# A change to a kernel

A Trainium2 kernel in raw Bass. Each change is traced through the code before it is run; then its result is given, and at the end why.

## The inputs

From the reference program:

~~~python
kernel_name = 'mk_gps_d1_gnn_r8_19b7ab'
~~~

The reference program's inputs, by name, type and shape:

~~~text
x: float32 [2500, 256]
src: int32 [42500]
dst: int32 [42500]
edge_attr_18: float32 [42500, 18]
edge_attr_256: float32 [42500, 256]
edge_attr_54: float32 [42500, 54]
L0_gnn_w_f1a: float32 [54, 64]
L0_gnn_w_f1b: float32 [64, 256]
L0_gnn_w_f2a: float32 [18, 64]
L0_gnn_w_f2b: float32 [64, 256]
L0_gnn_c1_wl: float32 [256, 256]
L0_gnn_c1_bl: float32 [256]
L0_gnn_c1_wr: float32 [256, 256]
L0_gnn_c2_wl: float32 [256, 256]
L0_gnn_c2_bl: float32 [256]
L0_gnn_c2_wr: float32 [256, 256]
L0_gnn_lin1_w: float32 [256, 256]
L0_gnn_lin1_b: float32 [256]
L0_gnn_lin2_w: float32 [256, 256]
L0_gnn_lin2_b: float32 [256]
L0_gnn_cat_w: float32 [512, 256]
L0_gnn_cat_b: float32 [256]
L0_gnn_gn_w: float32 [256]
L0_gnn_gn_b: float32 [256]
L0_gnn_gn_ms: float32 [256]
L0_mix_wq: float32 [256, 256]
L0_mix_bq: float32 [256]
L0_mix_wk: float32 [256, 256]
L0_mix_bk: float32 [256]
L0_mix_wv: float32 [256, 256]
L0_mix_bv: float32 [256]
L0_mix_wo: float32 [256, 256]
L0_mix_bo: float32 [256]
L0_ffn_W_gat: float32 [256, 16]
L0_ffn_att_src: float32 [4, 4]
L0_ffn_att_dst: float32 [4, 4]
L0_ffn_b_gat: float32 [16]
L0_ffn_ln_gamma: float32 [16]
L0_ffn_ln_beta: float32 [16]
L0_ffn_W1: float32 [4, 256, 512]
L0_ffn_b1: float32 [4, 512]
L0_ffn_W2: float32 [4, 512, 256]
L0_ffn_b2: float32 [4, 256]
L0_ffn_edge_index: int32 [2, 131072]
~~~

## The kernel

This version passes the check below. Parts that the changes do not touch are left out, as marked.

~~~python
from contextlib import ExitStack
import numpy as np
import concourse.bass as bass
from concourse import mybir
ALU = mybir.AluOpType
ACT = mybir.ActivationFunctionType
F32 = mybir.dt.float32
BF16 = mybir.dt.bfloat16
I32 = mybir.dt.int32
AX = mybir.AxisListType.X
RMAX = bass.bass_isa.ReduceOp.max
P = 128
N = 2500
C = 256
NB = 125
T = N // NB
NW = 500
NC = N // NW
BW = NW // NB
E1 = 42500
CT = 7
CH = P * CT
NCH = 48
# ... lines 24 to 29 stand in the diff
HEADS, NEXP = 4, 4
HE = HEADS * NEXP
TS = HE + HEADS
TD = 2 * HEADS
# ... lines 34 to 39 stand in the diff
CNT = 52
CCOLS = CNT * ROUNDS
# ... lines 42 to 46 left out
class Steps:
    def __init__(self, eng, sem):
        self.eng, self.sem, self.base, self.k = eng, sem, 0, 0
    def did(self, ins):
        ins.then_inc(self.sem, 1)
        self.k += 1
    def settle(self):
        self.eng.wait_ge(self.sem, self.base + self.k)
    def then(self, ins):
        self.did(ins)
        self.settle()
    def restart(self, base):
        self.base, self.k = base, 0
def build(nc, x, src, dst, ea54, ea256, edges, wf1aT, wf1b, wlrT, lin, catw, vecs,
          wkv, bkv, wq, wo, wgat, atts, attd, bgat, lng, lnb,
          w1, b1, w2, b2, out):
    with ExitStack() as ctx:
        def sb(name, shape, dt=F32):
            return ctx.enter_context(nc.sbuf_tensor(name, shape, dt))
        def sem(name):
            return ctx.enter_context(nc.semaphore(name))
        psum = ctx.enter_context(nc.psum_tensor("psum", [P, 8, 512], F32))
        bank = [psum[:, i, :] for i in range(8)]
        xn_d = nc.dram_tensor("xn_rows", [N, C], F32).ap()
# ... lines 71 to 76 stand in the diff
        ones = sb("ones", [P, P])
        iota = sb("iota", [P, P])
        hmask = sb("hmask", [P, P])
        stats = sb("stats", [P, T, 6])
        mv = sb("mv", [P, T, 2])
# ... lines 82 to 87 stand in the diff
        fbias = sb("fbias", [P, 4])
        srt = sb("srt", [P, 8])
        small = sb("small", [P, 2 * NWIN])
        ared = sb("ared", [P, 2 * NWIN])
        cellf = sb("cellf", [P, 8])
        celli = sb("celli", [P, 8], I32)
# ... lines 94 to 105 left out
        LOW = 20856
        low = sb("low", [P, LOW])
        HIGH = 15400
        high = sb("high", [P, HIGH])
        def cut(buf, off, *shape, dt=None):
            n = int(np.prod(shape))
            v = buf[:, off:off + n]
            if dt is not None:
                v = v.bitcast(dt)
                if dt == BF16:
                    shape = shape[:-1] + (shape[-1] * 2,)
            if len(shape) == 1:
                return v
            names = "abcd"[:len(shape)]
            return v.rearrange(f"p ({' '.join(names)}) -> p {' '.join(names)}",
                               **{c: s for c, s in zip(names[1:], shape[1:])})
# ... lines 122 to 124 left out
        mixT = cut(low, o, 2, N); o += 2 * N
# ... lines 126 to 129 left out
        wf = cut(low, o, C); o += C
        assert o <= LOW
        rows_n = cut(low, 0, T, C)
# ... lines 133 to 150 stand in the diff
        gate = [m[:, :, C:2 * C] for m in msgs]
# ... lines 152 to 159 left out
        HT = cut(high, o, 2, N)
        rows2 = cut(high, o, T, C); o += T * C
# ... lines 162 to 168 left out
        tab = cut(high, o, T, 24); o += T * 24
        td = cut(high, o, T, TD); o += T * TD
# ... lines 171 to 181 left out
        V = cut(high, o, G, TS); o += G * TS
# ... lines 183 to 185 left out
        wg = cut(high, o, 2, 24); o += 48
        attb = cut(high, o, 2 * HE); o += 2 * HE
        mx = cut(high, o, 16); o += 16
# ... lines 189 to 194 stand in the diff
        o = GATS
# ... lines 196 to 213 left out
        assert o <= 4096
# ... lines 215 to 221 stand in the diff
        s_vec = sem("vector_steps")
        s_vec2 = sem("vector_steps_second_half")
        s_mark = sem("waits_passed")
        s_act = sem("scalar_steps")
        s_fold = sem("folds_multiplied")
        s_foldc = sem("folds_copied")
        s_st = sem("stats_ready")
        s_sd = sem("deviation_ready")
        s_xn = sem("rows_normalised")
        s_xnd = sem("rows_stored")
        s_tp = sem("rows_transposed")
# ... lines 233 to 249 stand in the diff
        s_dl = sem("destinations_loaded")
        s_dm = sem("windows_measured")
        s_ar = sem("reduced_over_partitions")
# ... lines 253 to 272 left out
        s_ct = sem("cat_taken")
# ... lines 274 to 279 stand in the diff
        s_w1 = [sem(f"expert_weights_loaded{i}") for i in range(2)]
        s_gl = sem("gat_vectors_loaded")
        s_wg = sem("gat_weights_ready")
        s_tt = sem("tables_multiplied")
# ... lines 284 to 289 stand in the diff
        s_z = sem("logits_ready")
# ... lines 291 to 307 left out
        x_v = x.rearrange("(t p) c -> p t c", p=NB)
# ... lines 309 to 311 left out
        def over(v, *shape):
            return v.unsqueeze(len(shape) - 1).broadcast_to(shape)
# ... lines 314 to 320 stand in the diff
            sp.dma_start(high[0:64, 0:54], wf1aT).then_inc(s_w[0], 16)
            sp.dma_start(high[0:64, 64:64 + C], wf1b).then_inc(s_w[0], 16)
            sp.dma_start(cols[:, 0:2 * CMU], vecs).then_inc(s_w[0], 16)
            sp.dma_start(b1c[:, :], b1).then_inc(s_w[0], 16)
            sp.dma_start(wkv_s, wkv.rearrange("(k p) n -> p k n", p=P)).then_inc(s_w[1], 16)
            sp.dma_start(bkv_s, bkv.partition_broadcast(P)).then_inc(s_w[1], 16)
# ... lines 327 to 350 left out
            sp.dma_start(esrc, edges[0].rearrange("(p c) -> p c", p=P)).then_inc(s_el, 16)
            sp.dma_start(edst, edges[1].rearrange("(p c) -> p c", p=P)).then_inc(s_el, 16)
# ... lines 353 to 359 stand in the diff
            for i, v in enumerate((bgat, lng, lnb)):
                sp.dma_start(bgb[:, HE * i:HE * i + HE], v.partition_broadcast(P)).then_inc(s_gl, 16)
# ... lines 362 to 367 stand in the diff
            sp.dma_start(last[:, 0:TS], tsrc_d[N - 1, :].partition_broadcast(P)).then_inc(s_last, 16)
# ... lines 369 to 382 left out
        def _(pool):
# ... lines 384 to 394 left out
            with pool.Fori(0, npass) as p:
                with pool.Fori(0, NCH // DEPTH) as i:
                    for j in range(DEPTH):
                        pool.wait_ge(s_idx[j], (p * (NCH // DEPTH) + i) * 16 + 16)
                        pool.sem_inc(s_mark, 1)
                        for t in range(CT):
                            pool.indirect_dma_start(
                                gath[j][:, t, :], None, xn_d,
                                bass.IndirectOffsetOnAxis(ap=srci[:, j, t:t + 1], axis=0)).then_inc(s_gath[j], 16)
# ... lines 404 to 410 stand in the diff
                pool.wait_ge(s_ki, r + 1)
                pool.sem_inc(s_mark, 1)
                for t in range(G):
                    pool.indirect_dma_start(GA[:, t, :], None, tsrc_d,
                                            bass.IndirectOffsetOnAxis(ap=sI[:, t:t + 1], axis=0)).then_inc(s_gg, 16)
                    pool.indirect_dma_start(GB[:, t, :], None, tdst_d,
                                            bass.IndirectOffsetOnAxis(ap=dG[:, t:t + 1], axis=0)).then_inc(s_gg, 16)
# ... lines 418 to 422 left out
        def _(pe):
# ... lines 424 to 432 left out
            for b in range(2):
                for mm in range(2):
                    for k in range(2):
                        ins = pe.matmul(bank[5][:, 2 * b + mm:2 * b + mm + 1], linw[:, b, k, P * mm:P * mm + P],
# ... lines 437 to 495 stand in the diff
                pe.wait_ge(s_feat[j % 2], use * 16)
# ... lines 497 to 538 left out
            with pe.Fori(0, NC) as n:
# ... lines 540 to 551 left out
                for mm in range(2):
                    pe.wait_ge(s_ct, n * 2 + (mm + 1))
                    for k in range(4):
# ... lines 555 to 576 stand in the diff
            pe.matmul(bank[7][0:RB, 0:RB], zeros[:, 0:RB], zeros[:, 0:RB], start=True, stop=True,
# ... lines 578 to 618 left out
        def _(act):
            act.sem_inc(s_linf, 2)
            act.sem_inc(s_lin, 4)
            act.sem_inc(s_scat, DEPTH)
            act.sem_inc(s_wcp, 2)
            act.sem_inc(s_acc, 2)
            act.sem_inc(s_wt, 2)
            act.sem_inc(s_sc, 2)
            act.sem_inc(s_cs, 1)
            act.sem_inc(s_yt, 2)
            act.sem_inc(s_y, 2)
            act.sem_inc(s_h2, 4)
# ... lines 631 to 640 stand in the diff
            act.wait_ge(s_fold, 3)
# ... lines 642 to 671 stand in the diff
                with act.Fori(0, NWIN // 2) as i:
                    for w in range(2):
# ... lines 674 to 676 left out
                        act.copy(wsum[w], bank[w]).then_inc(s_wcp, 1)
            act.wait_ge(s_scat, npass * NCH + DEPTH)
            with act.Fori(0, NC) as n:
                act.wait_ge(s_cp, n * 2 + 2)
                for u in range(4):
                    act.wait_ge(s_de, n * 4 + (u + 1))
                    act.activation(L[:, u, :], bank[u][:, 0:NW], ACT.Identity,
                                   bias=fbias[:, u:u + 1]).then_inc(s_da, 1)
# ... lines 685 to 691 stand in the diff
                               accum_out=col(CVAR, mm)).then_inc(s_gs, 1)
# ... lines 693 to 700 stand in the diff
            for e in range(NEXP):
                with act.Fori(0, NC) as n:
                    r = n + e * NC
                    for h in range(2):
                        act.wait_ge(s_y, r * 2 + (h + 1))
                        for mm in range(HM):
                            act.wait_ge(s_h1, r * 8 + (h * 4 + mm + 1))
                            act.activation(hid[h][:, mm, :], bank[mm][:, 0:HALF],
                                           ACT.Gelu, bias=b1c[:, e * HM + mm:e * HM + mm + 1]).then_inc(s_h2, 1)
# ... lines 710 to 716 left out
            act.activation(es[0:NB], es[0:NB], ACT.Exp).then_inc(s_ez, 1)
            act.activation(el[0:NB], el[0:NB], ACT.Exp).then_inc(s_ez, 1)
            act.wait_ge(s_a1, 2)
            act.activation(sd[0:NB, :], sc[0:NB, :, 0], ACT.Sqrt, bias=epsc[0:NB, :]).then_inc(s_ez, 1)
            act.wait_ge(s_a1, 3)
            act.activation(gg[0:NB], gg[0:NB], ACT.Exp).then_inc(s_ez, 1)
        @block.vector
        def _(dve):
# ... lines 725 to 730 stand in the diff
            for g in range(4):
# ... lines 732 to 736 left out
            st.then(dve.tensor_copy(drel[:, :, :], drel[:, :, :].bitcast(I32)))
            st.did(dve.tensor_reduce(small[:, 0:NWIN], drel_w, AX, ALU.min))
# ... lines 739 to 760 stand in the diff
            st.did(TT(drel_w, drel_w, over(ared[:, 0:NWIN], P, NWIN, 2 * CT), ALU.add))
            st.then(TT(small[:, 0:NWIN], ared[:, NWIN:2 * NWIN], ared[:, 0:NWIN], ALU.add))
            st.then(dve.tensor_reduce(cellf[:, 0:1], small[:, 0:NWIN], AX, ALU.max))
# ... lines 764 to 766 left out
            st.did(TS1(basef[:, :], ared[0:1, 0:NWIN], -1.0, None, ALU.mult))
            st.settle()
            dve.tensor_copy(basei[:, :], basef[:, :]).then_inc(s_base, 1)
# ... lines 770 to 786 stand in the diff
            dve.wait_ge(s_kvs, T)
            st.settle()
            for c in range(2):
                st.did(TT(kvbd[:, c, 0, :], bank[6 + c][:, 0:P], hmask[:, :], ALU.mult))
                ins = TS1(kvbd[:, c, 1, :], hmask[:, :], bank[6 + c][:, P:P + 1], None, ALU.mult)
# ... lines 792 to 813 stand in the diff
            halves = (slice(0, 4), slice(4, CT))
            banks = (psum[:, 2:4, :].rearrange("p b (t c) -> p (b t) c", c=C),
                     psum[:, 4:6, :].rearrange("p b (t c) -> p (b t) c", c=C)[:, 0:CT - 4, :])
# ... lines 817 to 857 left out
            v0 = npass * 2 + v0
# ... lines 859 to 874 left out
            dve.wait_ge(s_ar, 2)
# ... lines 876 to 878 left out
            st.then(TS1(cellf[:, 1:3], cellf[:, 1:3], MAGIC, None, ALU.add))
            st.then(TS1(cellf[:, 1:3], cellf[:, 1:3], -MAGIC, 1.0, ALU.add, ALU.max))
            st.then(dve.tensor_copy(celli[:, 1:3], cellf[:, 1:3]))
            dve.sem_inc(s_mark, 1)
            srem = dve.value_load(celli[0:1, 1:2], min_val=1, max_val=EC // 8 - SORTS * NC)
            v0 = v0 + st.k
            def sort_step(s):
                st.did(dve.max(srt[:, :], ekey))
                st.settle()
                dve.sem_inc(s_mark, 1)
                st.did(dve.match_replace(ekey, srt[:, :], ekey, 0.0))
                st.then(dve.tensor_copy(kbuf[:, bass.ds(s * 8, 8)], srt[:, :]))
                dve.sem_inc(s_mark, 1)
            with dve.Fori(0, NC) as n:
                st.restart(n * (3 * SORTS) + v0)
                for u in range(4):
                    dve.wait_ge(s_da, n * 4 + (u + 5))
                    STT(L[:, u, :], L[:, u, :], 0.1, L[:, u, :], ALU.mult, ALU.max).then_inc(s_dL, 1)
# ... lines 897 to 911 stand in the diff
            dve.wait_ge(s_gq, 1)
# ... lines 913 to 951 stand in the diff
            def indices(r):
                st.then(TS1(kI, kbuf[:, bass.ds(r * G, G)], -1.0, None, ALU.add))
# ... lines 954 to 958 left out
                dve.sem_inc(s_ki, 1) if False else None
# ... lines 960 to 991 left out
            v0 = st.k
# ... lines 993 to 1007 left out
            v0 = v0 + ROUNDS * per
# ... lines 1009 to 1013 left out
            v0 = rem * per + v0
# ... lines 1015 to 1116 left out
    out = nc.dram_tensor("out_rows", (N, C), F32, kind="ExternalOutput").ap()
# ... lines 1118 to 1120 left out
~~~

## The check

Each version is built for the chip and then run in the instruction-level simulator with its race detector on. The run must end, and the outputs must be finite and agree with the reference within bounds. A version can fail by a data race, a semaphore race, a deadlock, NaN or inf, wrong values, a read of memory that it has not written, or a refusal by the build. The simulator fills memory that was never written with NaN and refuses most reads of bytes that still belong to an earlier tile.

## Change 1, to the kernel above

~~~diff
--- before.py
+++ after.py
@@ -24,6 +24,7 @@
 WIN = 128
 NWIN = NCH // 2
 DEPTH = 3
+KV = 4
 BODY = 12
 E2 = 131072
 EC = E2 // P
@@ -34,6 +35,7 @@
 G = 6
 HG = 3
 ROUNDS = NC * NEXP
+SAFE = 16.0
 SORTS = 4
 KCAP = EC + 8
 RB = 50
@@ -71,6 +73,7 @@
         tsrc_d = nc.dram_tensor("source_rows", [N, TS], F32).ap()
         tdst_d = nc.dram_tensor("dest_rows", [N, TD], F32).ap()
         agg_d = nc.dram_tensor("counts", [RB, RB], F32).ap()
+        smax_d = nc.dram_tensor("segment_maxima", [N, HEADS], F32).ap()
         x_rows = sb("x_rows", [P, T, C])
         xT = sb("xT", [P, 2, N])
         ident = sb("ident", [P, P])
@@ -82,6 +85,8 @@
         sd = sb("sd", [P, T])
         rs = sb("rs", [P, T])
         epsc = sb("epsc", [P, 1])
+        tinyc = sb("tinyc", [P, 1])
+        gsum = sb("gsum", [P, 2, NC])
         NCOL = 14
         cols = sb("cols", [P, 2 * NCOL])
         b1c = sb("b1c", [P, NEXP * HM])
@@ -133,18 +138,24 @@
         m = T * C
         wkv_s = cut(low, m, 2, 512); m += 1024
         bkv_s = cut(low, m, 512); m += 512
-        kraw = cut(low, m, 2, C); m += 512
-        kexp = cut(low, m, 2, C); m += 512
-        vrow = cut(low, m, 2, 2, P + 1); m += 4 * (P + 1)
+        kraw = cut(low, m, KV, C); m += KV * C
+        kexp = cut(low, m, KV, C); m += KV * C
+        vrow = cut(low, m, KV, 2, P + 1); m += KV * 2 * (P + 1)
         kvbd = cut(low, m, 2, 2, P); m += 512
         assert m <= 4 * HTW
         m = 0
         qraw = cut(low, m, 2, NW); m += 2 * NW
+        qrel = cut(low, m, 2, NW); m += 2 * NW
         qexp = cut(low, m, 2, NW); m += 2 * NW
         nrm = cut(low, m, 2, NW); m += 2 * NW
         att = cut(low, m, 2, NW); m += 2 * NW
         assert m <= T * C
         Y = cut(low, 0, T, NEXP, C)
+        smt = cut(low, 0, N, HEADS)
+        smf = cut(low, 0, N * HEADS)
+        smr = cut(low, N * HEADS, N * HEADS)
+        smo = cut(low, N * HEADS, N)
+        niota = cut(low, N * HEADS + N, N)
         o = 0
         msgs = [cut(high, o + i * CT * 2 * C, CT, 2 * C) for i in range(DEPTH)]; o += DEPTH * CT * 2 * C
         gath = [m[:, :, 0:C] for m in msgs]
@@ -189,6 +200,14 @@
         mall = cut(high, o, 16); o += 16
         GATS = o
         o = 4096
+        ssrc = cut(high, o, EC, dt=I32); o += EC
+        sdst = cut(high, o, EC, dt=I32); o += EC
+        sidx = cut(high, o, 1, dt=I32); o += 1
+        sdf = cut(high, o, 1); o += 1
+        srow = cut(high, o, TS); o += TS
+        srel = cut(high, o, HEADS); o += HEADS
+        smx = cut(high, o, T, HEADS); o += T * HEADS
+        o = 4096
         hid = [cut(high, o + i * HM * HALF, HM, HALF) for i in range(2)]; o += 2 * HM * HALF
         outer = [cut(high, o + i * HG * T * TS, HG, T, TS) for i in range(2)]; o += 2 * HG * T * TS
         assert o <= 4096 + T * C, o
@@ -215,7 +234,7 @@
         def col(i, mm):
             return cols[:, 2 * i + mm:2 * i + mm + 1]
         (CBL1, CBL2, CLB1, CLB2, CCAT, CGW, CGB, CGM, CBQ, CBO, CMU, CA, CBB, CVAR) = range(NCOL)
-        s_x = sem("x_loaded")
+        s_x = [sem(f"x_loaded{g}") for g in range(NC)]
         s_w = [sem(f"weights_loaded{i}") for i in range(3)]
         s_cst = sem("constants_made")
         s_pool = sem("pool_steps")
@@ -233,17 +252,16 @@
         s_tc = sem("transposes_copied")
         s_kv = sem("kv_multiplied")
         s_kvu = sem("kv_taken")
-        s_km = sem("k_clipped")
+        s_km = sem("k_biased")
         s_ke = sem("k_exponent")
         s_pk = sem("k_feature_ready")
         s_kvs = sem("kv_summed")
         s_bd = sem("kv_masked")
         s_q = sem("q_multiplied")
-        s_qr = sem("q_taken")
-        s_qm = sem("q_clipped")
         s_qe = sem("q_exponent")
         s_pq = sem("q_feature_ready")
         s_qn = sem("attention_multiplied")
+        s_nr = sem("normaliser_taken")
         s_at = sem("attention_normalised")
         s_wo = sem("mix_multiplied")
         s_mix = sem("mix_taken")
@@ -274,6 +292,8 @@
         s_gs = sem("graphnorm_squares")
         s_gv = sem("graphnorm_steps")
         s_gq = sem("graphnorm_root")
+        s_gn = sem("graphnorm_applied")
+        s_gc = sem("graphnorm_coefficients")
         s_yT = sem("sum_by_feature_ready")
         s_yb = sem("sum_transposed")
         s_x1 = sem("sum_rows_ready")
@@ -284,6 +304,15 @@
         s_tm = sem("logits_reduced")
         s_tb = sem("tables_ready")
         s_ts = sem("tables_stored")
+        s_wide = sem("span_compared")
+        s_se = sem("slow_edges_loaded")
+        s_sv = sem("slow_vector_steps")
+        s_si = sem("slow_sources_ready")
+        s_sg = sem("slow_sources_gathered")
+        s_sm = sem("slow_maxima_by_partition")
+        s_sr = sem("slow_maxima_reduced")
+        s_sd2 = sem("slow_maxima_stored")
+        s_sl = sem("slow_maxima_loaded")
         s_last = sem("last_source_loaded")
         s_ki = sem("round_indices_ready")
         s_gg = sem("round_gathered")
@@ -314,7 +343,7 @@
         @block.sync
         def _(sp):
             for g in range(NC):
-                sp.dma_start(x_rows[0:NB, BW * g:BW * g + BW, :], x_v[:, BW * g:BW * g + BW, :]).then_inc(s_x, 16)
+                sp.dma_start(x_rows[0:NB, BW * g:BW * g + BW, :], x_v[:, BW * g:BW * g + BW, :]).then_inc(s_x[g], 16)
             sp.dma_start(drel[:, :, :].bitcast(I32), dst.rearrange("c p t -> p c t")).then_inc(s_dl, 16)
             sp.dma_start(wlr, wlrT.rearrange("w (k p) n -> p w k n", p=P)).then_inc(s_w[0], 16)
             sp.dma_start(linw, lin.rearrange("b (k p) n -> p b k n", p=P)).then_inc(s_w[0], 16)
@@ -353,7 +382,7 @@
             for e in range(2):
                 sp.dma_start(W1s[e], w1[e].rearrange("(k p) n -> p k n", p=P)).then_inc(s_w1[e], 16)
                 sp.dma_start(W2s[e], w2[e].rearrange("(k p) n -> p k n", p=P)).then_inc(s_w1[e], 16)
-            sp.wait_ge(s_yT, 1)
+            sp.wait_ge(s_yT, NC)
             sp.dma_start(wg[:, :, 0:HE], wgat.rearrange("(k p) n -> p k n", p=P)).then_inc(s_gl, 16)
             sp.dma_start(attb[:, 0:HE], atts.partition_broadcast(P)).then_inc(s_gl, 16)
             sp.dma_start(attb[:, HE:2 * HE], attd.partition_broadcast(P)).then_inc(s_gl, 16)
@@ -362,6 +391,15 @@
             sp.dma_start(b2b, b2.rearrange("e c -> (e c)").partition_broadcast(P)).then_inc(s_gl, 16)
             sp.wait_ge(s_tb, 1)
             sp.dma_start(tsrc_d.rearrange("(t p) c -> p t c", p=NB), tab[0:NB, :, 0:TS]).then_inc(s_ts, 16)
+            sp.wait_ge(s_wide, 1)
+            wide = sp.value_load(celli[0:1, 3:4], min_val=0, max_val=1)
+            with sp.If(wide):
+                sp.dma_start(ssrc, edges[0].rearrange("(p c) -> p c", p=P)).then_inc(s_se, 16)
+                sp.dma_start(sdst, edges[1].rearrange("(p c) -> p c", p=P)).then_inc(s_se, 16)
+                sp.wait_ge(s_sr, 1)
+                sp.dma_start(smax_d.rearrange("n h -> (n h)").unsqueeze(0), smr[0:1, :]).then_inc(s_sd2, 16)
+                sp.wait_ge(s_sd2, 16)
+                sp.dma_start(smx[0:NB], smax_d.rearrange("(t p) h -> p t h", p=NB)).then_inc(s_sl, 16)
             sp.wait_ge(s_tb, 2)
             sp.dma_start(tdst_d.rearrange("(t p) c -> p t c", p=NB), td[0:NB]).then_inc(s_ts, 16)
             sp.wait_ge(s_ts, 32)
@@ -404,7 +442,18 @@
             pool.wait_ge(s_dm, 2)
             pool.partition_all_reduce(ared[:, 0:1], small[:, 0:1], P, RMAX).then_inc(s_ar, 1)
             pool.wait_ge(s_tm, 1)
-            pool.partition_all_reduce(mall[0:NB, 0:4], mx[0:NB, 0:4], NB, RMAX).then_inc(s_ar, 1)
+            pool.partition_all_reduce(mall[:, 0:8], mx[:, 0:8], P, RMAX).then_inc(s_ar, 1)
+            pool.wait_ge(s_wide, 1)
+            wide = pool.value_load(celli[0:1, 3:4], min_val=0, max_val=1)
+            with pool.If(wide):
+                pool.wait_ge(s_ts, 16)
+                with pool.Fori(0, EC) as c:
+                    pool.wait_ge(s_si, c + 1)
+                    pool.sem_inc(s_mark, 1)
+                    pool.indirect_dma_start(srow, None, tsrc_d,
+                                            bass.IndirectOffsetOnAxis(ap=sidx, axis=0)).then_inc(s_sg, 16)
+                pool.wait_ge(s_sm, 1)
+                pool.partition_all_reduce(smr, smf, P, RMAX).then_inc(s_sr, 1)
             pool.wait_ge(s_ts, 32)
             rem = pool.value_load(celli[0:1, 2:3], min_val=1, max_val=(EC - G * ROUNDS) // G + 1)
             def gathers(r):
@@ -437,59 +486,69 @@
                                         col(CBL1 + b, k), start=(k == 0), stop=(k == 1))
             ins.then_inc(s_fold, 1)
             pe.wait_ge(s_cst, 1)
-            def turn_rows(rows, ready0, used0):
-                for g in range(NC):
-                    pe.wait_ge(s_xn, ready0 + BW * (g + 1))
-                    for k in range(2):
-                        u = used0 + 2 * g + k
-                        if u >= 4:
-                            pe.wait_ge(s_tc, u - 3)
-                        for b in range(BW):
-                            ins = pe.transpose(bank[u % 4][:, NB * b:NB * b + NB],
-                                               rows[0:NB, BW * g + b, P * k:P * k + P], ident[0:NB, 0:NB])
-                        ins.then_inc(s_tp, 1)
+            def turn_rows(rows, g, ready, used, banks):
+                pe.wait_ge(s_xn, ready + BW * (g + 1))
+                for k in range(2):
+                    u = used + 2 * g + k
+                    if 2 * g + k >= len(banks):
+                        pe.wait_ge(s_tc, u - len(banks) + 1)
+                    for b in range(BW):
+                        ins = pe.transpose(banks[(2 * g + k) % len(banks)][:, NB * b:NB * b + NB],
+                                           rows[0:NB, BW * g + b, P * k:P * k + P], ident[0:NB, 0:NB])
+                    ins.then_inc(s_tp, 1)
             pe.wait_ge(s_foldc, 2)
-            turn_rows(rows_n, 0, 0)
+            for g in range(NC):
+                turn_rows(rows_n, g, 0, 0, bank[0:4])
             pe.wait_ge(s_w[1], 16 * 5)
             def kv_sum(t):
                 pe.wait_ge(s_pk, t + 1)
                 for c in range(2):
-                    ins = pe.matmul(bank[6 + c][:, 0:P + 1], kraw[0:NB, t % 2, P * c:P * c + P],
-                                    vrow[0:NB, t % 2, c, :], start=(t == 0), stop=(t == T - 1))
+                    ins = pe.matmul(bank[6 + c][:, 0:P + 1], kexp[0:NB, t % KV, P * c:P * c + P],
+                                    vrow[0:NB, t % KV, c, :], start=(t == 0), stop=(t == T - 1))
                 ins.then_inc(s_kvs, 1)
+            pe.wait_ge(s_foldc, 3)
             for t in range(T):
-                pe.wait_ge(s_tc, 2 * (t // BW) + 2)
-                if t >= 2:
-                    pe.wait_ge(s_kvu, t - 1)
-                else:
-                    pe.wait_ge(s_foldc, 3)
+                pe.wait_ge(s_tc, 2 * NC if t >= 2 else 2)
+                if t >= KV:
+                    pe.wait_ge(s_kvu, t - KV + 1)
                 for k in range(2):
-                    ins = pe.matmul(bank[4 + t % 2][0:NB, :], xT[:, k, NB * t:NB * t + NB], wkv_s[:, k, :],
+                    ins = pe.matmul(bank[(4, 5, 2, 3)[t % KV]][0:NB, :], xT[:, k, NB * t:NB * t + NB], wkv_s[:, k, :],
                                     start=(k == 0), stop=(k == 1))
                 ins.then_inc(s_kv, 1)
-                if t >= 1:
-                    kv_sum(t - 1)
+                if t >= 2:
+                    kv_sum(t - 2)
+            kv_sum(T - 2)
             kv_sum(T - 1)
-            pe.wait_ge(s_tc, 2 * NC)
-            with pe.Fori(0, NC) as n:
+            def queries(n):
                 for c in range(2):
                     for k in range(2):
                         ins = pe.matmul(bank[c][:, 0:NW], wq_s[:, k, P * c:P * c + P], xT[:, k, bass.ds(n * NW, NW)],
                                         start=(k == 0), stop=(k == 1))
                     ins.then_inc(s_q, 1)
-                pe.wait_ge(s_bd, 1)
+            def attend(n):
                 for c in range(2):
-                    pe.wait_ge(s_pq, n * 2 + c + 1)
+                    pe.wait_ge(s_pq, n * 2 + (c + 1))
+                    pe.wait_ge(s_at, n * 2 + (c + 1))
                     pe.matmul(bank[2 + 2 * c][:, 0:NW], kvbd[:, c, 0, :], qraw[:, c, :], start=True, stop=True)
                     pe.matmul(bank[3 + 2 * c][:, 0:NW], kvbd[:, c, 1, :], qraw[:, c, :],
                               start=True, stop=True).then_inc(s_qn, 1)
-                pe.wait_ge(s_at, n * 2 + 2)
+            def mix(n):
+                pe.wait_ge(s_at, n * 2 + 4)
+                pe.wait_ge(s_mix, n * 2 + 2)
                 for mm in range(2):
                     for k in range(2):
                         ins = pe.matmul(bank[6 + mm][:, 0:NW], wo_s[:, k, P * mm:P * mm + P], att[:, k, :],
                                         start=(k == 0), stop=(k == 1))
                     ins.then_inc(s_wo, 1)
-            pe.wait_ge(s_mix, 2 * NC)
+            queries(0)
+            pe.wait_ge(s_bd, 1)
+            with pe.Fori(0, NC - 1) as n:
+                attend(n)
+                queries(n + 1)
+                mix(n)
+            attend(NC - 1)
+            mix(NC - 1)
+            pe.wait_ge(s_mix, 2 * NC + 2)
             pe.wait_ge(s_base, 1)
             npass = pe.value_load(celli[0:1, 0:1], min_val=1, max_val=N // WIN + 1)
             def filters(q, use, j):
@@ -555,22 +614,33 @@
                         ins = pe.matmul(bank[4 + mm][:, 0:NW], cat[:, k, P * mm:P * mm + P], L[:, k, :],
                                         start=(k == 0), stop=(k == 3))
                     ins.then_inc(s_cp, 1)
-            pe.wait_ge(s_yT, 1)
-            for t in range(T):
-                if t >= 4:
-                    pe.wait_ge(s_x1, t - 3)
-                for k in range(2):
-                    ins = pe.transpose(bank[t % 4][0:NB, P * k:P * k + P], mixT[:, k, NB * t:NB * t + NB], ident[:, :])
-                ins.then_inc(s_yb, 1)
-            pe.wait_ge(s_x1, T)
-            turn_rows(rows2, T, 2 * NC)
-            pe.wait_ge(s_tc, 4 * NC)
-            pe.wait_ge(s_wg, 1)
-            for t in range(T):
-                for k in range(2):
-                    ins = pe.matmul(bank[4][0:NB, 24 * t:24 * t + 24], xT[:, k, NB * t:NB * t + NB], wg[:, k, :],
-                                    start=(k == 0), stop=(k == 1))
-            ins.then_inc(s_tt, 1)
+            def turn_back(g):
+                pe.wait_ge(s_yT, g + 1)
+                for t in range(BW * g, BW * g + BW):
+                    if t >= 4:
+                        pe.wait_ge(s_x1, t - 3)
+                    for k in range(2):
+                        ins = pe.transpose(bank[t % 4][0:NB, P * k:P * k + P], mixT[:, k, NB * t:NB * t + NB],
+                                           ident[:, :])
+                    ins.then_inc(s_yb, 1)
+            def table(g):
+                pe.wait_ge(s_tc, 2 * NC + 2 * g + 2)
+                for t in range(BW * g, BW * g + BW):
+                    for k in range(2):
+                        ins = pe.matmul(bank[4][0:NB, 24 * t:24 * t + 24], xT[:, k, NB * t:NB * t + NB], wg[:, k, :],
+                                        start=(k == 0), stop=(k == 1))
+                return ins
+            pe.wait_ge(s_ct, 2 * NC + 2)
+            turn_back(0)
+            for g in range(1, NC + 1):
+                if g < NC:
+                    turn_back(g)
+                turn_rows(rows2, g - 1, T, 2 * NC, bank[5:8])
+                if g == 2:
+                    pe.wait_ge(s_wg, 1)
+                if g >= 2:
+                    table(g - 2)
+            table(NC - 1).then_inc(s_tt, 1)
             pe.wait_ge(s_zero, 1)
             pe.matmul(bank[6][0:NB, 0:T * TS], zeros[:, 0:NB], zeros[:, 0:T * TS], start=True, stop=True,
                       skip_group_check=True)
@@ -631,10 +701,13 @@
             act.sem_inc(s_da, 4)
             act.sem_inc(s_ct, 2)
             act.sem_inc(s_cp, 2)
-            act.sem_inc(s_qn, 2)
-            def deviation(k):
-                act.wait_ge(s_st, k)
-                act.activation(sd[0:NB, :], mv[0:NB, :, 1], ACT.Sqrt, bias=epsc[0:NB, :]).then_inc(s_sd, 1)
+            act.sem_inc(s_at, 2)
+            act.sem_inc(s_mix, 2)
+            act.sem_inc(s_nr, 2)
+            def deviation(k, g):
+                b = slice(BW * g, BW * g + BW)
+                act.wait_ge(s_st, NC * k + g + 1)
+                act.activation(sd[0:NB, b], mv[0:NB, b, 1], ACT.Sqrt, bias=epsc[0:NB, :]).then_inc(s_sd, 1)
             act.wait_ge(s_fold, 1)
             act.wait_ge(s_fz, 1)
             act.copy(wf[0:54, :], bank[0][0:54, 0:C]).then_inc(s_foldc, 1)
@@ -642,30 +715,48 @@
             for w in range(4):
                 ins = act.copy(fw[:, w, :, :].rearrange("p a b -> p (a b)"), bank[1 + w])
             ins.then_inc(s_foldc, 1)
-            deviation(1)
-            def turned(used0):
-                for g in range(NC):
-                    for k in range(2):
-                        u = used0 + 2 * g + k
-                        act.wait_ge(s_tp, u + 1)
-                        act.copy(xT[:, k, NW * g:NW * g + NW], bank[u % 4][:, 0:NW]).then_inc(s_tc, 1)
-            turned(0)
+            def turned(g, used, banks):
+                for k in range(2):
+                    act.wait_ge(s_tp, used + 2 * g + k + 1)
+                    act.copy(xT[:, k, NW * g:NW * g + NW],
+                             banks[(2 * g + k) % len(banks)][:, 0:NW]).then_inc(s_tc, 1)
+            deviation(0, 0)
+            for g in range(NC):
+                if g + 1 < NC:
+                    deviation(0, g + 1)
+                turned(g, 0, bank[0:4])
             for t in range(T):
                 act.wait_ge(s_km, t + 1)
-                act.activation(kexp[0:NB, t % 2, :], kexp[0:NB, t % 2, :], ACT.Exp).then_inc(s_ke, 1)
+                act.activation(kexp[0:NB, t % KV, :], kraw[0:NB, t % KV, :], ACT.Exp)
+                act.activation(kraw[0:NB, t % KV, :], kraw[0:NB, t % KV, :], ACT.Relu).then_inc(s_ke, 1)
             act.wait_ge(s_xnd, 16 * NC)
-            with act.Fori(0, NC) as n:
-                act.wait_ge(s_qn, n * 2 + 2)
+            def query_parts(n):
                 for c in range(2):
                     act.wait_ge(s_q, n * 2 + (c + 1))
-                    act.activation(qraw[:, c, :], bank[c][:, 0:NW], ACT.Identity, bias=col(CBQ, c)).then_inc(s_qr, 1)
+                    act.wait_ge(s_pq, n * 2 + c)
+                    act.activation(qexp[:, c, :], bank[c][:, 0:NW], ACT.Exp, bias=col(CBQ, c))
+                    act.activation(qrel[:, c, :], bank[c][:, 0:NW], ACT.Relu, bias=col(CBQ, c)).then_inc(s_qe, 1)
+            def normaliser(n):
                 for c in range(2):
-                    act.wait_ge(s_qm, n * 2 + (c + 1))
-                    act.activation(qexp[:, c, :], qexp[:, c, :], ACT.Exp).then_inc(s_qe, 1)
+                    act.wait_ge(s_qn, n * 2 + (c + 1))
+                    act.wait_ge(s_at, n * 2 + (c + 1))
+                    act.activation(nrm[:, c, :], bank[3 + 2 * c][:, 0:NW], ACT.Identity,
+                                   bias=tinyc[:, :]).then_inc(s_nr, 1)
+            def mixed(n):
                 for mm in range(2):
                     act.wait_ge(s_wo, n * 2 + (mm + 1))
                     act.activation(mixT[:, mm, bass.ds(n * NW, NW)], bank[6 + mm][:, 0:NW], ACT.Identity,
                                    bias=col(CBO, mm)).then_inc(s_mix, 1)
+            for c in range(2):
+                act.wait_ge(s_q, c + 1)
+                act.activation(qexp[:, c, :], bank[c][:, 0:NW], ACT.Exp, bias=col(CBQ, c))
+                act.activation(qrel[:, c, :], bank[c][:, 0:NW], ACT.Relu, bias=col(CBQ, c)).then_inc(s_qe, 1)
+            with act.Fori(0, NC - 1) as n:
+                normaliser(n)
+                query_parts(n + 1)
+                mixed(n)
+            normaliser(NC - 1)
+            mixed(NC - 1)
             act.wait_ge(s_base, 1)
             npass = act.value_load(celli[0:1, 0:1], min_val=1, max_val=N // WIN + 1)
             with act.Fori(0, npass) as p:
@@ -685,7 +776,7 @@
                 for mm in range(2):
                     act.wait_ge(s_cp, n * 2 + (mm + 3))
                     act.activation(HT[:, mm, bass.ds(n * NW, NW)], bank[4 + mm][:, 0:NW], ACT.Identity,
-                                   bias=col(CCAT, mm)).then_inc(s_ct, 1)
+                                   bias=col(CCAT, mm), accum_out=gsum[:, mm, bass.ds(n, 1)]).then_inc(s_ct, 1)
             act.wait_ge(s_gv, 1)
             for mm in range(2):
                 act.activation(hT[:, mm, 0:N], HT[:, mm, :], ACT.Square, bias=col(CMU, mm),
@@ -693,8 +784,17 @@
             act.wait_ge(s_gs, 2)
             act.activation(cols[:, 2 * CVAR:2 * CVAR + 2], cols[:, 2 * CVAR:2 * CVAR + 2], ACT.Sqrt,
                            bias=epsc[:, :], scale=1.0 / N).then_inc(s_gq, 1)
-            deviation(2)
-            turned(2 * NC)
+            act.wait_ge(s_gc, 1)
+            for g in range(NC):
+                for mm in range(2):
+                    v = HT[:, mm, NW * g:NW * g + NW]
+                    ins = act.activation(v, v, ACT.Identity, bias=col(CBB, mm), scale=col(CA, mm))
+                ins.then_inc(s_gn, 1)
+            deviation(1, 0)
+            for g in range(NC):
+                if g + 1 < NC:
+                    deviation(1, g + 1)
+                turned(g, 2 * NC, bank[5:8])
             def exponents(r):
                 act.wait_ge(s_z, r + 1)
                 act.activation(ez, z, ACT.Exp).then_inc(s_ez, 1)
@@ -725,6 +825,7 @@
             st = Steps(dve, s_vec)
             TT, TS1, STT = dve.tensor_tensor, dve.tensor_scalar, dve.scalar_tensor_tensor
             st.did(dve.memset(epsc[:, :], EPS))
+            st.did(dve.memset(tinyc[:, :], 1e-6))
             st.did(dve.memset(hmask[:, :], 0.0))
             st.did(dve.memset(vrow[:, :, :, P:P + 1], 1.0))
             st.settle()
@@ -739,22 +840,26 @@
             dve.tensor_reduce(small[:, NWIN:2 * NWIN], drel_w, AX, ALU.max)
             st.settle()
             dve.tensor_scalar(small[:, 0:NWIN], small[:, 0:NWIN], -1.0, None, ALU.mult).then_inc(s_dm, 1)
-            def normalise(rows, out_rows, k):
-                for t in range(T):
-                    if k == 0:
-                        dve.wait_ge(s_x, 16 * (t // BW + 1)) if t % BW == 0 and False else None
+            def measure(rows, g):
+                for t in range(BW * g, BW * g + BW):
                     st.did(dve.bn_stats(stats[0:NB, t, :], rows[0:NB, t, :]))
                 st.settle()
-                for t in range(T):
+                for t in range(BW * g, BW * g + BW):
                     ins = dve.bn_aggr(mv[0:NB, t, :], stats[0:NB, t, :])
                 ins.then_inc(s_st, 1)
-                dve.wait_ge(s_sd, k + 1)
-                st.then(dve.reciprocal(rs[0:NB, :], sd[0:NB, :]))
-                for t in range(T):
+            def normalise(rows, out_rows, k, g):
+                b = slice(BW * g, BW * g + BW)
+                dve.wait_ge(s_sd, NC * k + g + 1)
+                st.then(dve.reciprocal(rs[0:NB, b], sd[0:NB, b]))
+                for t in range(BW * g, BW * g + BW):
                     TS1(out_rows[0:NB, t, :], rows[0:NB, t, :], mv[0:NB, t, 0:1], rs[0:NB, t:t + 1],
                         ALU.subtract, ALU.mult).then_inc(s_xn, 1)
-            dve.wait_ge(s_x, 16 * NC)
-            normalise(x_rows, rows_n, 0)
+            for g in range(NC):
+                dve.wait_ge(s_x[g], 16)
+                measure(x_rows, g)
+                if g:
+                    normalise(x_rows, rows_n, 0, g - 1)
+            normalise(x_rows, rows_n, 0, NC - 1)
             dve.wait_ge(s_fold, 3)
             TT(fbias[:, :], bank[5][:, 0:4], cols[:, 2 * CLB1:2 * CLB1 + 4], ALU.add).then_inc(s_foldc, 1)
             dve.wait_ge(s_ar, 1)
@@ -770,17 +875,16 @@
             dve.wait_ge(s_w[1], 16 * 5)
             def key_map(t):
                 dve.wait_ge(s_ke, t + 1)
-                STT(kraw[0:NB, t % 2, :], kraw[0:NB, t % 2, :], 0.0, kexp[0:NB, t % 2, :],
-                    ALU.max, ALU.add).then_inc(s_pk, 1)
+                STT(kexp[0:NB, t % KV, :], kexp[0:NB, t % KV, :], 1.0, kraw[0:NB, t % KV, :],
+                    ALU.min, ALU.add).then_inc(s_pk, 1)
             for t in range(T):
                 dve.wait_ge(s_kv, t + 1)
-                if t >= 2:
-                    dve.wait_ge(s_kvs, t - 1)
-                st.did(TT(kraw[0:NB, t % 2, :], bank[4 + t % 2][0:NB, 0:C], bkv_s[0:NB, 0:C], ALU.add))
-                TT(vrow[0:NB, t % 2, :, 0:P], bank[4 + t % 2][0:NB, C:2 * C].rearrange("p (c n) -> p c n", c=2),
+                if t >= KV:
+                    dve.wait_ge(s_kvs, t - KV + 1)
+                i = (4, 5, 2, 3)[t % KV]
+                TT(kraw[0:NB, t % KV, :], bank[i][0:NB, 0:C], bkv_s[0:NB, 0:C], ALU.add).then_inc(s_km, 1)
+                TT(vrow[0:NB, t % KV, :, 0:P], bank[i][0:NB, C:2 * C].rearrange("p (c n) -> p c n", c=2),
                    bkv_s[0:NB, C:2 * C].rearrange("p (c n) -> p c n", c=2), ALU.add).then_inc(s_kvu, 1)
-                st.settle()
-                TS1(kexp[0:NB, t % 2, :], kraw[0:NB, t % 2, :], 0.0, None, ALU.min).then_inc(s_km, 1)
                 if t >= 1:
                     key_map(t - 1)
             key_map(T - 1)
@@ -792,22 +896,30 @@
             ins.then_inc(s_bd, 1)
             dve.wait_ge(s_xnd, 16 * NC)
             v0 = st.k
-            with dve.Fori(0, NC) as n:
-                st.restart(n * 4 + v0)
-                for c in range(2):
-                    dve.wait_ge(s_qr, n * 2 + (c + 1))
-                    TS1(qexp[:, c, :], qraw[:, c, :], 0.0, None, ALU.min).then_inc(s_qm, 1)
+            def query_map(n):
                 for c in range(2):
                     dve.wait_ge(s_qe, n * 2 + (c + 1))
-                    STT(qraw[:, c, :], qraw[:, c, :], 0.0, qexp[:, c, :], ALU.max, ALU.add).then_inc(s_pq, 1)
+                    STT(qraw[:, c, :], qexp[:, c, :], 1.0, qrel[:, c, :], ALU.min, ALU.add).then_inc(s_pq, 1)
+            def normalised(n):
+                st.restart(n * 2 + v0)
                 for c in range(2):
-                    dve.wait_ge(s_qn, n * 2 + (c + 3))
-                    st.then(TS1(nrm[:, c, :], bank[3 + 2 * c][:, 0:NW], 1e-6, None, ALU.add))
+                    dve.wait_ge(s_nr, n * 2 + (c + 3))
                     st.then(dve.reciprocal(nrm[:, c, :], nrm[:, c, :]))
+                    dve.wait_ge(s_wo, n * 2)
                     TT(att[:, c, :], bank[2 + 2 * c][:, 0:NW], nrm[:, c, :], ALU.mult).then_inc(s_at, 1)
-            st.restart(v0 + 4 * NC)
+            query_map(0)
+            st.restart(v0)
+            for c in range(2):
+                dve.wait_ge(s_nr, c + 3)
+                st.then(dve.reciprocal(nrm[:, c, :], nrm[:, c, :]))
+                TT(att[:, c, :], bank[2 + 2 * c][:, 0:NW], nrm[:, c, :], ALU.mult).then_inc(s_at, 1)
+            with dve.Fori(1, NC) as n:
+                dve.wait_ge(s_qn, n * 2)
+                query_map(n)
+                normalised(n)
+            st.restart(v0 + 2 * NC)
             npass = dve.value_load(celli[0:1, 0:1], min_val=1, max_val=N // WIN + 1)
-            dve.wait_ge(s_mix, 2 * NC)
+            dve.wait_ge(s_mix, 2 * NC + 2)
             st.then(dve.memset(low[:, 0:4 * HTW], 0.0))
             dve.wait_ge(s_cst, 2)
             v0 = st.base + st.k
@@ -897,15 +1009,9 @@
                 for s in range(SORTS):
                     sort_step(n * SORTS + s)
             v0 = v0 + 3 * SORTS * NC
-            with dve.Fori(0, srem) as s:
-                st.restart(s * 3 + v0)
-                sort_step(s + SORTS * NC)
-            st.restart(srem * 3 + v0)
-            st.settle()
-            dve.sem_inc(s_mark, 1)
-            st = Steps(dve, s_vec2)
+            sk, st = st, Steps(dve, s_vec2)
             dve.wait_ge(s_ct, 2 * NC + 2)
-            st.then(dve.tensor_reduce(cols[:, 2 * CA:2 * CA + 2], HT, AX, ALU.add))
+            st.then(dve.tensor_reduce(cols[:, 2 * CA:2 * CA + 2], gsum[:, :, :], AX, ALU.add))
             STT(cols[:, 2 * CMU:2 * CMU + 2], cols[:, 2 * CA:2 * CA + 2], -1.0 / N, cols[:, 2 * CGM:2 * CGM + 2],
                 ALU.mult, ALU.mult).then_inc(s_gv, 1)
             dve.wait_ge(s_gv, 1)
@@ -913,39 +1019,91 @@
             st.then(dve.reciprocal(cols[:, 2 * CA:2 * CA + 2], cols[:, 2 * CVAR:2 * CVAR + 2]))
             st.then(TT(cols[:, 2 * CA:2 * CA + 2], cols[:, 2 * CA:2 * CA + 2], cols[:, 2 * CGW:2 * CGW + 2], ALU.mult))
             st.then(TT(cols[:, 2 * CBB:2 * CBB + 2], cols[:, 2 * CA:2 * CA + 2], cols[:, 2 * CMU:2 * CMU + 2], ALU.mult))
-            st.then(TT(cols[:, 2 * CBB:2 * CBB + 2], cols[:, 2 * CBB:2 * CBB + 2], cols[:, 2 * CGB:2 * CGB + 2], ALU.add))
-            for mm in range(2):
-                st.did(TS1(HT[:, mm, :], HT[:, mm, :], col(CA, mm), col(CBB, mm), ALU.mult, ALU.add))
-            st.settle()
-            dve.wait_ge(s_mix, 2 * NC)
-            TT(mixT, HT, mixT, ALU.add).then_inc(s_yT, 1)
-            for t in range(T):
-                dve.wait_ge(s_yb, t + 1)
-                TT(x_rows[0:NB, t, :], bank[t % 4][0:NB, 0:C], x_rows[0:NB, t, :], ALU.add).then_inc(s_x1, 1)
-            dve.wait_ge(s_x1, T)
-            dve.wait_ge(s_yT, 1)
-            normalise(x_rows, rows2, 1)
-            dve.wait_ge(s_gl, 16 * 7)
-            for i in range(2):
-                for k in range(2):
-                    st.did(TT(V.rearrange("p a b -> p (a b)")[:, (2 * i + k) * HE:(2 * i + k + 1) * HE], wg[:, k, 0:HE],
-                              attb[:, HE * i:HE * i + HE], ALU.mult))
-            st.settle()
-            for i in range(2):
-                for k in range(2):
-                    ins = dve.tensor_reduce(wg[:, k, HE + 4 * i:HE + 4 * i + 4],
-                                            V.rearrange("p a b -> p (a b)")[:, (2 * i + k) * HE:(2 * i + k + 1) * HE]
-                                            .rearrange("p (h e) -> p h e", h=HEADS), AX, ALU.add)
-            ins.then_inc(s_wg, 1)
+            TT(cols[:, 2 * CBB:2 * CBB + 2], cols[:, 2 * CBB:2 * CBB + 2], cols[:, 2 * CGB:2 * CGB + 2],
+               ALU.add).then_inc(s_gc, 1)
+            for g in range(NC):
+                dve.wait_ge(s_gn, g + 1)
+                v = slice(NW * g, NW * g + NW)
+                TT(mixT[:, :, v], HT[:, :, v], mixT[:, :, v], ALU.add).then_inc(s_yT, 1)
+            def fold_logits():
+                dve.wait_ge(s_gl, 16 * 7)
+                for i in range(2):
+                    for k in range(2):
+                        st.did(TT(V.rearrange("p a b -> p (a b)")[:, (2 * i + k) * HE:(2 * i + k + 1) * HE], wg[:, k, 0:HE],
+                                  attb[:, HE * i:HE * i + HE], ALU.mult))
+                st.settle()
+                for i in range(2):
+                    for k in range(2):
+                        ins = dve.tensor_reduce(wg[:, k, HE + 4 * i:HE + 4 * i + 4],
+                                                V.rearrange("p a b -> p (a b)")[:, (2 * i + k) * HE:(2 * i + k + 1) * HE]
+                                                .rearrange("p (h e) -> p h e", h=HEADS), AX, ALU.add)
+                ins.then_inc(s_wg, 1)
+            for g in range(NC):
+                for t in range(BW * g, BW * g + BW):
+                    dve.wait_ge(s_yb, t + 1)
+                    TT(x_rows[0:NB, t, :], bank[t % 4][0:NB, 0:C], x_rows[0:NB, t, :], ALU.add).then_inc(s_x1, 1)
+                dve.wait_ge(s_x1, BW * (g + 1))
+                measure(x_rows, g)
+                if g == 0:
+                    dve.wait_ge(s_yT, NC)
+                if g:
+                    normalise(x_rows, rows2, 1, g - 1)
+                if g == 1:
+                    fold_logits()
+            normalise(x_rows, rows2, 1, NC - 1)
+            with dve.Fori(0, srem) as s:
+                sk.restart(s * 3 + v0)
+                sort_step(s + SORTS * NC)
+            sk.restart(srem * 3 + v0)
+            sk.settle()
+            dve.sem_inc(s_mark, 1)
             dve.memset(zeros, 0.0).then_inc(s_zero, 1)
             dve.wait_ge(s_tt, 1)
             dve.tensor_copy(tab[0:NB], bank[4][0:NB, 0:24 * T].rearrange("p (t c) -> p t c", t=T)).then_inc(s_tb, 1)
             dve.wait_ge(s_tb, 1)
-            dve.tensor_reduce(mx[0:NB, 0:4], tab[0:NB, :, HE:TS].rearrange("p t h -> p h t"), AX, ALU.max).then_inc(s_tm, 1)
+            st.then(dve.memset(mx, -3e38))
+            st.did(dve.tensor_reduce(mx[0:NB, 0:4], tab[0:NB, :, HE:TS].rearrange("p t h -> p h t"), AX, ALU.max))
+            st.then(dve.tensor_reduce(mx[0:NB, 4:8], tab[0:NB, :, HE:TS].rearrange("p t h -> p h t"), AX, ALU.min))
+            TS1(mx[0:NB, 4:8], mx[0:NB, 4:8], -1.0, None, ALU.mult).then_inc(s_tm, 1)
             st.did(dve.tensor_copy(td[0:NB, :, 0:4], tab[0:NB, :, TS:24]))
             dve.wait_ge(s_ar, 3)
             st.then(TT(td[0:NB, :, 4:8], tab[0:NB, :, TS:24],
                        mall[0:NB, 0:4].unsqueeze(1).broadcast_to((NB, T, 4)), ALU.add))
+            st.then(TT(mx[:, 8:12], mall[:, 0:4], mall[:, 4:8], ALU.add))
+            st.then(dve.tensor_reduce(cellf[:, 3:4], mx[:, 8:12], AX, ALU.max))
+            st.then(TS1(cellf[:, 3:4], cellf[:, 3:4], SAFE, None, ALU.is_gt))
+            dve.tensor_copy(celli[:, 3:4], cellf[:, 3:4]).then_inc(s_wide, 1)
+            dve.wait_ge(s_wide, 1)
+            dve.sem_inc(s_mark, 1)
+            wide = dve.value_load(celli[0:1, 3:4], min_val=0, max_val=1)
+            with dve.If(wide):
+                sv = Steps(dve, s_sv)
+                sv.did(dve.memset(smf, 0.0))
+                sv.did(dve.tensor_scalar(niota[:, 0:P], iota[:, :], 0.0, None, ALU.add))
+                sv.settle()
+                for b in range(1, -(-N // P)):
+                    w = min(P, N - P * b)
+                    sv.did(TS1(niota[:, P * b:P * b + w], iota[:, 0:w], float(P * b), None, ALU.add))
+                dve.wait_ge(s_se, 32)
+                sv.settle()
+                with dve.Fori(0, EC) as c:
+                    sv.restart(c * (4 + 2 * HEADS) + (1 + -(-N // P)))
+                    sv.settle()
+                    sv.did(dve.tensor_copy(sdf, sdst[:, bass.ds(c, 1)]))
+                    sv.then(dve.tensor_copy(srel[:, 0:1], ssrc[:, bass.ds(c, 1)]))
+                    sv.then(TS1(srel[:, 0:1], srel[:, 0:1], float(N - 1), None, ALU.min))
+                    dve.tensor_copy(sidx, srel[:, 0:1]).then_inc(s_si, 1)
+                    dve.wait_ge(s_sg, c * 16 + 16)
+                    sv.then(TT(srel, srow[:, HE:TS], mall[:, 4:8], ALU.add))
+                    for h in range(HEADS):
+                        sv.then(TS1(smo, niota, sdf, srel[:, h:h + 1], ALU.is_equal, ALU.mult))
+                        sv.then(TT(smt[:, :, h], smt[:, :, h], smo, ALU.max))
+                dve.sem_inc(s_sm, 1)
+                dve.wait_ge(s_sl, 16)
+                sv.restart(EC * (4 + 2 * HEADS) + (1 + -(-N // P)))
+                sv.then(TT(smx[0:NB], smx[0:NB], mall[0:NB, 4:8].unsqueeze(1).broadcast_to((NB, T, 4)), ALU.subtract))
+                sv.then(TT(smx[0:NB], smx[0:NB], tab[0:NB, :, HE:TS], ALU.max))
+                sv.then(TT(td[0:NB, :, 4:8], tab[0:NB, :, TS:24], smx[0:NB], ALU.add))
             STT(td[0:NB, :, 4:8], td[0:NB, :, 4:8], 0.2, td[0:NB, :, 4:8], ALU.mult, ALU.max).then_inc(s_tb, 1)
             dve.wait_ge(s_tb, 2)
             rem = dve.value_load(celli[0:1, 2:3], min_val=1, max_val=(EC - G * ROUNDS) // G + 1)
~~~

### Trace

1. The hunks in order.
 - Constants KV and SAFE. New DRAM tensor `smax_d`, SBUF `tinyc`, `gsum`.
 - Low buffer: `kraw`, `kexp`, `vrow` go from 2 to KV=4 slots; `qrel`, `smt`, `smf`, `smr`, `smo`, `niota` are added. High buffer: `ssrc`, `sdst`, `sidx`, `srow`, `smx` at 4096.
 - Semaphores: `s_x` per group; `s_qr`, `s_qm` dropped; `s_nr`, `s_gn`, `s_gc`, `s_wide` and the slow-path ones added.
 - SP and Pool: the `wide` branch and an all-partition reduction of `mx[:, 0:8]`.
 - PE: `turn_rows` per group, key sums two tiles behind, queries skewed by one chunk, table per group.
 - ACT: deviation and turning per group, Relu and Exp for features, normaliser read, GraphNorm affine.
 - DVE: `measure`/`normalise` split, key and query maps, the sort tail moved behind the second normalisation with `sk, st = st, Steps(dve, s_vec2)`, and the `wide` branch.

2. Space. `smt` takes low words 0 to 10000, `smr` 10000 to 20000, `smo` 10000 to 12500, `niota` 12500 to 15000; LOW is 20856. `smr` overlays `smo` and `niota`, yet Pool writes it after `s_sm`, which follows settled steps. For KV=4 the region from 5120 ends at 5120+1024+512+1024+1024+1032+512 = 10248, guarded by `assert m <= 4 * HTW`; HTW is not printed. `gsum` and `tinyc` add 44 bytes. No fault shows.

3. Is a key bank or slot reused early? Tiles use banks (4,5,2,3). t=0 waits `s_foldc` 3 and `s_tc` 2; t=2 waits `s_tc` 10, so the transposes are out of banks 2 and 3. t=4 waits `s_kvu` 1, and the Vector engine's t=4 waits `s_kvs` 1, given by `kv_sum(0)` issued at PE t=2. That needs `s_pk` 1, from `key_map(0)` at Vector t=1. At t=19 the waits are `s_kvu` 16 and `s_kvs` 16. `s_kvu` follows `s_km` on the in-order Vector engine, and `key_map(t-4)` precedes the `s_kvs` count. Closed.

4. Does the query pipeline lock? `s_at`, `s_mix` and `s_nr` start at 2. `attend(0)` waits `s_pq` 1, 2 and `s_at` 1, 2. `normaliser(0)` waits `s_qn` 1, 2 and lifts `s_nr` to 4; the Vector engine waits 3 and 4. `queries(1)` follows `attend(0)`, whose `s_pq` waits imply ACT has read banks 0 and 1. `query_parts(1)` c=0 waits `s_pq` 2; c=1 waits `s_pq` 3, which `query_map(1)` gives from c=0 alone. `mix(0)` waits `s_at` 4, `s_mix` 2. `normalised(1)` waits `s_wo` 2. At n=4 `mix(4)` waits `s_at` 12 = 2+10. `s_mix` ends at 12, matching `2 * NC + 2`. Step counts are two per chunk, matching `n * 2 + v0`. Closed.

5. Does the second normalisation lock? PE issues `turn_back(0)`, `turn_back(1)`, then `turn_rows(rows2, 0)`. The Vector engine adds and measures group 0, waits `s_yT` 5, measures group 1, then normalises group 0. ACT gives `s_gn` for all groups before `deviation(1, 0)`. `fold_logits` waits `s_gl`, whose loads SP issues after `s_yT` 5; PE needs `s_wg` only at g=2, after the rows of group 1, and those come from the Vector engine's g=2 trip, after `fold_logits`. rows2 overlaying HT is covered by the wait for `s_yT` at NC. No cycle shows.

6. Which counter does the moved sort tail use? The function reads:
 `def sort_step(s): st.did(dve.max(srt[:, :], ekey)); st.settle() ...`
 It takes no Steps argument. `st` is a free name, a variable of the enclosing `_`, looked up when `sort_step` is called. In the chunk loop `st` is the `s_vec` object. The new line rebinds it:
 `sk, st = st, Steps(dve, s_vec2)`
 The tail then runs `sk.restart(s * 3 + v0)` followed by `sort_step(s + SORTS * NC)`. Is `sk` used inside `sort_step`? It is not; the three `did` calls go to `s_vec2`.

7. Counts in the tail. `v0 = v0 + 3 * SORTS * NC` adds 60, which is what the five chunk trips gave `s_vec`. So `s_vec` stands at v0 when the tail starts, and the normalisation in between raises only `s_vec2` and named semaphores. Let `s_vec2` be K then. Trip 0: `max` lifts `s_vec2` to K+1 and the wait is for K+1; `match_replace` and the copy lift it to K+3, with a wait for K+3. Correct for one trip, on the other semaphore.

8. After the loop:
 `sk.restart(srem * 3 + v0)` and `sk.settle()`
 emit a wait for `s_vec >= v0 + 3 * srem`. `srem` has `min_val=1`, so at least v0+3 is required. Can another instruction raise `s_vec`? The counter is reached only through the Steps object now called `sk`, and `sk.did` is never called after the rebinding; `st` is on `s_vec2`, `sv` on `s_sv`. `s_vec` stays at v0. The Vector queue stops there, before `dve.memset(zeros, 0.0)` and its `s_zero`; PE then waits at `s_zero` 1, and Pool at `s_tm` 1. The wait can never pass for any legal `srem`.

9. Could something fail earlier inside the loop? With `srem` of 2 or more, trip 1 lifts `s_vec2` from K+3 but still waits for K+1, since `st` is never restarted. That wait is already met, so `match_replace` reads `srt` while `max` may be in flight. The Trainium skill's VectorE page says its DRAIN does not make a same-engine read-after-write safe, so this would be a race. `srem` is the clamped surplus beyond 20 sort steps (160 entries per partition); the lines that form it are left out. The clamp to 1 and 20 rounds of 6 columns suggest one trip as the usual case, without proving it.

10. The `wide` branch lies after the stopped wait, so its gathers and loops are not reached. The GraphNorm sums in `gsum` are written by ACT in all five chunks before `s_ct` 12, and raise nothing.

11. Weighing. The wait in `sk.settle()` is unmeetable on every schedule and for every input. The race in step 9 would come earlier, but depends on a trip count of at least 2. The forecast is a hang: the Vector engine stops behind the moved sort tail while the other engines wait for it.

Verdict before the run: it deadlocks (chance of passing: 3 in 100).

### Result

The version deadlocked.

~~~text
DeadlockException: Deadlock detected!
simulate(): machine quiescent with 15 timeline(s) still parked — deadlock:
  The program has branches, so an instruction said to be still to come may never run.
  Core 0: DVE is stuck at I-5246 (EventSemaphore, just before kernel.py:1060): vector_steps (Sem110) is 135 and must be >= 138. Everything found on this core that adds to it has run; DVE I-5043 (TensorCopy, kernel.py:1002) is the last in program order.
  Core 0: SP is stuck at I-279 (DMACopy, kernel.py:393): tables_ready (Sem182) is 0 and must be >= 1. DVE I-5249 (TensorCopy, kernel.py:1062) would add 1, but comes 2 instructions after I-5246, where DVE is stuck; 1 more instruction would add to it.
  Core 0: ACT is stuck at I-3081 (Activation, kernel.py:808): hidden_multiplied (Sem203) is 0 and must be >= 1. PE I-2053 (Matmult, kernel.py:667) would add 1, but comes 11 instructions after I-2017, where PE is stuck; 31 more instructions would add to it.
  Core 0: PL is stuck at I-440 (PartitionAllReduce, kernel.py:445): logits_reduced (Sem181) is 0 and must be >= 1. DVE I-5256 (TensorScalarPtr, kernel.py:1067) would add 1, but comes 6 instru
~~~

## Trying a fix

Steps 6 to 8 found it. In the message `vector_steps` is `s_vec`: 135 is `v0`, and 138 is `v0 + 3 * srem` with `srem` 1. A repair can count the tail's three instructions there; passing the counter to `sort_step` does that at both calls.

~~~diff
--- before.py
+++ after.py
@@ -995,5 +995,5 @@
             srem = dve.value_load(celli[0:1, 1:2], min_val=1, max_val=EC // 8 - SORTS * NC)
             v0 = v0 + st.k
-            def sort_step(s):
+            def sort_step(s, st):
                 st.did(dve.max(srt[:, :], ekey))
                 st.settle()
@@ -1008,5 +1008,5 @@
                     STT(L[:, u, :], L[:, u, :], 0.1, L[:, u, :], ALU.mult, ALU.max).then_inc(s_dL, 1)
                 for s in range(SORTS):
-                    sort_step(n * SORTS + s)
+                    sort_step(n * SORTS + s, st)
             v0 = v0 + 3 * SORTS * NC
             sk, st = st, Steps(dve, s_vec2)
@@ -1054,5 +1054,5 @@
             with dve.Fori(0, srem) as s:
                 sk.restart(s * 3 + v0)
-                sort_step(s + SORTS * NC)
+                sort_step(s + SORTS * NC, sk)
             sk.restart(srem * 3 + v0)
             sk.settle()
~~~

Each tail trip now adds three to `s_vec`, and `sk.restart(s * 3 + v0)` makes its waits match, so the closing wait for 138 is met. `s_vec2` keeps only its own steps, so later bases from `st.k` stay true. The risk is what the stop hid: the reduction over all partitions, the `wide` branch and the rounds. None shows a fault in printed lines, so a pass is favoured. Chance of passing: 77 in 100.

The patched version passed the check.

The run confirms that with the tail's steps counted on `s_vec` the program ends and its outputs agree; the patched version was not run on a chip. The patch cures the fault and gives up nothing: the tail stays behind the second normalisation and no wait is added. The result does not show whether the `wide` branch was taken, so that branch is not proven, nor is a tail of two or more trips.

## Why change 1 failed

The rule comes from the code: a wait passes only if enough increments of that same semaphore are issued. A function written in Python looks up a free name such as `st` when it is called. Before the change the tail ran ahead of the line that makes `st` the `s_vec2` counter, so the order of the lines alone kept its steps on `s_vec`.

A chip would hang too, since no later instruction there raises `s_vec` and `srem` has `min_val=1`.

The trace in hindsight. The forecast of a hang was right. Steps 6 to 8 decided it, and the run of the patched version bears them out.

Step 9 rested partly on lines left out, the ones that form `srem`. The gap in the message settles that one trip was required in the failing run, so the stale wait described for a second trip was not met there. The patched version does not have it: the tail calls `sort_step(s + SORTS * NC, sk)` after `sk.restart(s * 3 + v0)`.

Step 2 left HTW open; the build went through, so its assert held. Steps 3 to 5 found no lock in the reordered pipelines. The Vector engine got past them to the sort tail in the failing run, and the patched version ran to its end.

To carry over. When a change moves a helper's call past a rebinding of the counter that the helper takes from its enclosing scope, check which semaphore its increments reach and which one the following wait names.
